# Prefetch of the next group's row addresses on the sync queue, with a re-shaped address buffer and a re-paced schedule of row fetches

A Trainium2 kernel in raw Bass, reviewed for correctness before it was run.

## The reference

~~~python
import numpy as np
import jax
import jax.numpy as jnp
def _softmax(x, axis=-1):
    return jax.nn.softmax(x, axis=axis)
def _gelu(x):
    return jax.nn.gelu(x, approximate=True)
def _silu(x):
    return jax.nn.silu(x)
def _sigmoid(x):
    return jax.nn.sigmoid(x)
def _layernorm(x, axis=-1, eps=1e-05):
    m = jnp.mean(x, axis=axis, keepdims=True)
    v = jnp.var(x, axis=axis, keepdims=True)
    return (x - m) / jnp.sqrt(v + eps)
def _scatter_add(tgt, idx, src, axis=0):
    return tgt.at[idx].add(src)
def _segment_sum(src, seg, n):
    return jax.ops.segment_sum(src, seg, n)
kernel_name = 'mk_gps_d1_gnn_r8_b07dec'
def setup_inputs(seed: int=0):
    np.random.seed(seed)
    _w = jnp.asarray
    def _rec_inputs():
        import jax
        import jax.numpy as jnp
        _gk = jax.random.key(seed)
        x = -0.0003713 + 1 * jax.random.normal(jax.random.fold_in(_gk, 1), (6250, 256), jnp.float32)
        _s = jax.random.randint(jax.random.fold_in(_gk, 2), (100000,), 0, 6250, jnp.int32)
        _d = jax.random.randint(jax.random.fold_in(_gk, 3), (100000,), 0, 6250, jnp.int32)
        _loop = jnp.arange(6250, dtype=jnp.int32)
        src = jnp.concatenate([_s, _d, _loop])
        dst = jnp.concatenate([_d, _s, _loop])
        _o = jnp.argsort(dst, stable=True)
        src = src[_o]
        dst = dst[_o]
        edge_type_8 = jax.random.randint(jax.random.fold_in(_gk, 12), (206250,), 0, 8, jnp.int32)
        return (x, src, dst, edge_type_8)
    x, src, dst, edge_type_8 = _rec_inputs()
    def _L0_gnn_setup():
        import jax, jax.numpy as jnp
        import numpy as np
        N_NODES = 6250
        N_EDGES = 37500
        N_REL = 8
        D = 256
        N_LAYERS = 3
        def _rgcn_layer(x, W, root, bias, src, dst, seg):
            agg = jax.ops.segment_sum(x[src], seg, num_segments=N_REL * N_NODES)
            agg = agg.reshape(N_REL, N_NODES, -1)
            return jnp.einsum('rnd,rde->ne', agg, W) + x @ root + bias
        key = jax.random.key(seed)
        k1, k2, k3, k4, k5 = jax.random.split(key, 5)
        x = jax.random.normal(k1, (N_NODES, D), dtype=jnp.float32)
        scale = 1.0 / np.sqrt(D)
        weights = jax.random.normal(k2, (N_LAYERS, N_REL, D, D), dtype=jnp.float32) * scale
        roots = jax.random.normal(k3, (N_LAYERS, D, D), dtype=jnp.float32) * scale
        biases = jnp.zeros((N_LAYERS, D), dtype=jnp.float32)
        edge_index = jax.random.randint(k4, (2, N_EDGES), 0, N_NODES, dtype=jnp.int64)
        edge_type = jax.random.randint(k5, (N_EDGES,), 0, N_REL, dtype=jnp.int64)
        return {'x': x, 'weights': weights, 'roots': roots, 'biases': biases, 'edge_index': edge_index, 'edge_type': edge_type}
    _L0_gnn_all = _L0_gnn_setup()
    _L0_gnn_in = {k: v for k, v in _L0_gnn_all.items() if k in ('weights', 'roots', 'biases')}
    del _L0_gnn_all
    def _L0_mix_setup():
        import jax, jax.numpy as jnp
        import numpy as np
        B, N, C = (8, 1024, 256)
        HEADS, DH, KR = (8, 32, 4)
        INNER = HEADS * DH
        FF = 4 * C
        EPS = 1e-05
        def layernorm(x, g, b):
            mu = jnp.mean(x, axis=-1, keepdims=True)
            var = jnp.mean((x - mu) ** 2, axis=-1, keepdims=True)
            return (x - mu) * jax.lax.rsqrt(var + EPS) * g + b
        key = jax.random.key(seed)
        ks = jax.random.split(key, 16)
        s = 0.02
        return {'x': jax.random.normal(ks[0], (B, N, C), jnp.float32), 'ln1_g': jnp.ones((C,), jnp.float32), 'ln1_b': jnp.zeros((C,), jnp.float32), 'Wx': jax.random.normal(ks[1], (C, INNER), jnp.float32) * s, 'bx': jnp.zeros((INNER,), jnp.float32), 'Wq': jax.random.normal(ks[2], (DH, KR), jnp.float32) * s, 'Wk': jax.random.normal(ks[3], (DH, KR), jnp.float32) * s, 'Wv': jax.random.normal(ks[4], (DH, DH), jnp.float32) * s, 'Wo': jax.random.normal(ks[5], (INNER, C), jnp.float32) * s, 'bo': jnp.zeros((C,), jnp.float32), 'ln2_g': jnp.ones((C,), jnp.float32), 'ln2_b': jnp.zeros((C,), jnp.float32), 'W1': jax.random.normal(ks[6], (C, FF), jnp.float32) * s, 'b1': jnp.zeros((FF,), jnp.float32), 'W2': jax.random.normal(ks[7], (FF, C), jnp.float32) * s, 'b2': jnp.zeros((C,), jnp.float32)}
    _L0_mix_all = _L0_mix_setup()
    _L0_mix_in = {k: v for k, v in _L0_mix_all.items() if k in ('ln1_g', 'ln1_b', 'Wx', 'bx', 'Wq', 'Wk', 'Wv', 'Wo', 'bo', 'ln2_g', 'ln2_b', 'W1', 'b1', 'W2', 'b2')}
    del _L0_mix_all
    def _L0_ffn_setup():
        import jax, jax.numpy as jnp
        import numpy as np
        NUM_EXPERTS = 8
        TOP_K = 2
        B, S, D = (8, 1024, 256)
        def _moe(tokens, router_w, w1, b1, w2, b2):
            N = tokens.shape[0]
            E = router_w.shape[0]
            logits = tokens.astype(jnp.float32) @ router_w.astype(jnp.float32).T
            probs = jax.nn.softmax(logits, axis=-1)
            rw, re = jax.lax.top_k(probs, TOP_K)
            if TOP_K > 1:
                rw = rw / jnp.maximum(rw.sum(-1, keepdims=True), 1e-12)
            rw = rw.astype(tokens.dtype)
            combine = jnp.zeros((N, E), tokens.dtype).at[jnp.arange(N)[:, None], re].set(rw)
            out = tokens
            for e in range(E):
                h = jax.nn.gelu(tokens @ w1[e] + b1[e], approximate=False)
                y = h @ w2[e] + b2[e]
                out = out + combine[:, e:e + 1] * y
            return out
        key = jax.random.key(seed)
        ks = jax.random.split(key, 4)
        scale = 1.0 / np.sqrt(D).astype(np.float32)
        return {'input_embeddings': jax.random.normal(ks[0], (B, S, D), jnp.float32), 'router_w': jax.random.normal(ks[1], (NUM_EXPERTS, D), jnp.float32) * scale, 'w1': jax.random.normal(ks[2], (NUM_EXPERTS, D, D), jnp.float32) * scale, 'b1': jnp.zeros((NUM_EXPERTS, D), jnp.float32), 'w2': jax.random.normal(ks[3], (NUM_EXPERTS, D, D), jnp.float32) * scale, 'b2': jnp.zeros((NUM_EXPERTS, D), jnp.float32)}
    _L0_ffn_all = _L0_ffn_setup()
    _L0_ffn_in = {k: v for k, v in _L0_ffn_all.items() if k in ('router_w', 'w1', 'b1', 'w2', 'b2')}
    del _L0_ffn_all
    return {'x': x, 'src': src, 'dst': dst, 'edge_type_8': edge_type_8, 'L0_gnn_weights': _L0_gnn_in['weights'], 'L0_gnn_roots': _L0_gnn_in['roots'], 'L0_gnn_biases': _L0_gnn_in['biases'], 'L0_mix_ln1_g': _L0_mix_in['ln1_g'], 'L0_mix_ln1_b': _L0_mix_in['ln1_b'], 'L0_mix_Wx': _L0_mix_in['Wx'], 'L0_mix_bx': _L0_mix_in['bx'], 'L0_mix_Wq': _L0_mix_in['Wq'], 'L0_mix_Wk': _L0_mix_in['Wk'], 'L0_mix_Wv': _L0_mix_in['Wv'], 'L0_mix_Wo': _L0_mix_in['Wo'], 'L0_mix_bo': _L0_mix_in['bo'], 'L0_mix_ln2_g': _L0_mix_in['ln2_g'], 'L0_mix_ln2_b': _L0_mix_in['ln2_b'], 'L0_mix_W1': _L0_mix_in['W1'], 'L0_mix_b1': _L0_mix_in['b1'], 'L0_mix_W2': _L0_mix_in['W2'], 'L0_mix_b2': _L0_mix_in['b2'], 'L0_ffn_router_w': _L0_ffn_in['router_w'], 'L0_ffn_w1': _L0_ffn_in['w1'], 'L0_ffn_b1': _L0_ffn_in['b1'], 'L0_ffn_w2': _L0_ffn_in['w2'], 'L0_ffn_b2': _L0_ffn_in['b2']}
def reference(x, src, dst, edge_type_8, L0_gnn_weights, L0_gnn_roots, L0_gnn_biases, L0_mix_ln1_g, L0_mix_ln1_b, L0_mix_Wx, L0_mix_bx, L0_mix_Wq, L0_mix_Wk, L0_mix_Wv, L0_mix_Wo, L0_mix_bo, L0_mix_ln2_g, L0_mix_ln2_b, L0_mix_W1, L0_mix_b1, L0_mix_W2, L0_mix_b2, L0_ffn_router_w, L0_ffn_w1, L0_ffn_b1, L0_ffn_w2, L0_ffn_b2):
    import jax
    import jax.numpy as jnp
    def _L0_gnn_ref(x, weights, roots, biases, edge_index, edge_type):
        import jax, jax.numpy as jnp
        import numpy as np
        N_NODES = 6250
        N_EDGES = 37500
        N_REL = 8
        D = 256
        N_LAYERS = 3
        def _rgcn_layer(x, W, root, bias, src, dst, seg):
            agg = jax.ops.segment_sum(x[src], seg, num_segments=N_REL * N_NODES)
            agg = agg.reshape(N_REL, N_NODES, -1)
            return jnp.einsum('rnd,rde->ne', agg, W) + x @ root + bias
        src, dst = (edge_index[0], edge_index[1])
        seg = edge_type * N_NODES + dst
        h = x
        for l in range(N_LAYERS - 1):
            h = jax.nn.relu(_rgcn_layer(h, weights[l], roots[l], biases[l], src, dst, seg))
        h = jax.nn.sigmoid(_rgcn_layer(h, weights[-1], roots[-1], biases[-1], src, dst, seg))
        return h
    def _L0_mix_ref(x, ln1_g, ln1_b, Wx, bx, Wq, Wk, Wv, Wo, bo, ln2_g, ln2_b, W1, b1, W2, b2):
        import jax, jax.numpy as jnp
        import numpy as np
        B, N, C = (8, 1024, 256)
        HEADS, DH, KR = (8, 32, 4)
        INNER = HEADS * DH
        FF = 4 * C
        EPS = 1e-05
        def layernorm(x, g, b):
            mu = jnp.mean(x, axis=-1, keepdims=True)
            var = jnp.mean((x - mu) ** 2, axis=-1, keepdims=True)
            return (x - mu) * jax.lax.rsqrt(var + EPS) * g + b
        b, n, c = x.shape
        h = layernorm(x, ln1_g, ln1_b)
        xm = h @ Wx + bx
        xm = xm.reshape(b, n, HEADS, DH).transpose(0, 2, 1, 3)
        q = jax.nn.softmax(xm @ Wq, axis=-1)
        k = jax.nn.softmax(xm @ Wk, axis=-2)
        v = xm @ Wv
        kv = jnp.einsum('bhnr,bhnd->bhrd', k, v)
        qkv = jnp.einsum('bhnr,bhrd->bhnd', q, kv)
        attn = qkv.transpose(0, 2, 1, 3).reshape(b, n, INNER) @ Wo + bo
        fx = attn + x
        h2 = layernorm(fx, ln2_g, ln2_b)
        m = jax.nn.gelu(h2 @ W1 + b1, approximate=False) @ W2 + b2
        return m + fx
    def _L0_ffn_ref(input_embeddings, router_w, w1, b1, w2, b2):
        import jax, jax.numpy as jnp
        import numpy as np
        NUM_EXPERTS = 8
        TOP_K = 2
        B, S, D = (8, 1024, 256)
        def _moe(tokens, router_w, w1, b1, w2, b2):
            N = tokens.shape[0]
            E = router_w.shape[0]
            logits = tokens.astype(jnp.float32) @ router_w.astype(jnp.float32).T
            probs = jax.nn.softmax(logits, axis=-1)
            rw, re = jax.lax.top_k(probs, TOP_K)
            if TOP_K > 1:
                rw = rw / jnp.maximum(rw.sum(-1, keepdims=True), 1e-12)
            rw = rw.astype(tokens.dtype)
            combine = jnp.zeros((N, E), tokens.dtype).at[jnp.arange(N)[:, None], re].set(rw)
            out = tokens
            for e in range(E):
                h = jax.nn.gelu(tokens @ w1[e] + b1[e], approximate=False)
                y = h @ w2[e] + b2[e]
                out = out + combine[:, e:e + 1] * y
            return out
        b, s, d = input_embeddings.shape
        tokens = input_embeddings.reshape(b * s, d)
        return _moe(tokens, router_w, w1, b1, w2, b2).reshape(b, s, d)
    edge_index = jnp.stack([src, dst])
    xn = _layernorm(x, axis=-1)
    x = x + _L0_gnn_ref(xn, L0_gnn_weights, L0_gnn_roots, L0_gnn_biases, edge_index, edge_type_8) + _L0_mix_ref(xn[None], L0_mix_ln1_g, L0_mix_ln1_b, L0_mix_Wx, L0_mix_bx, L0_mix_Wq, L0_mix_Wk, L0_mix_Wv, L0_mix_Wo, L0_mix_bo, L0_mix_ln2_g, L0_mix_ln2_b, L0_mix_W1, L0_mix_b1, L0_mix_W2, L0_mix_b2)[0]
    x = x + _L0_ffn_ref(_layernorm(x, axis=-1)[None], L0_ffn_router_w, L0_ffn_w1, L0_ffn_b1, L0_ffn_w2, L0_ffn_b2)[0]
    return x
_drawn_inputs = setup_inputs
def setup_inputs(seed=0):
    import zlib
    import numpy as np
    out = dict(_drawn_inputs(seed))
    spreads = {'L0_gnn_biases': (0.0, 0.763),
     'L0_mix_ln1_g': (1.0, 0.6),
     'L0_mix_ln1_b': (0.0, 0.8),
     'L0_mix_bx': (0.0, 0.8),
     'L0_mix_bo': (0.0, 0.567),
     'L0_mix_ln2_g': (1.0, 0.6),
     'L0_mix_ln2_b': (0.0, 2.0),
     'L0_mix_b1': (0.0, 1.262),
     'L0_mix_b2': (0.0, 0.527),
     'L0_ffn_b1': (0.0, 0.499),
     'L0_ffn_b2': (0.0, 0.335)}
    factors = {'L0_mix_Wx': 8.0, 'L0_mix_Wq': 8.0, 'L0_mix_Wk': 8.0, 'L0_mix_Wv': 8.0, 'L0_mix_Wo': 8.0}
    for name, (base, spread) in spreads.items():
        noise = np.random.default_rng([zlib.crc32(name.encode()), seed]).standard_normal(out[name].shape)
        drawn = base * np.exp(spread * noise) if base else spread * noise
        out[name] = jnp.asarray(drawn.astype(out[name].dtype))
    for name, factor in factors.items():
        out[name] = (out[name] * factor).astype(out[name].dtype)
    return out
~~~

## The kernel before

This version passed the check below.

Parts that the change does not touch are left out, as marked.

~~~python
import numpy as np
import concourse.bass as bass
from concourse import mybir
from concourse.alu_op_type import AluOpType as ALU
from contextlib import ExitStack
FP32 = mybir.dt.float32
I32 = mybir.dt.int32
U32 = mybir.dt.uint32
U8 = mybir.dt.uint8
ACT = mybir.ActivationFunctionType
AX = mybir.AxisListType
EPS = 1e-5
WIN = 125
WIN_A = 112
TILE = 128
TILES = 4
RING = 8
STATIC = 7
FIRST = 3
HALF = 2
LN1 = 5
TURNS = 2
OWN_TILES = 1
ROWS_A_HALF = 5
ROWS_A_LOAD = 16
def gps_program(nc, t):
    nodes, D = t["x"].shape
    edges = t["src"].shape[0]
    R = t["L0_gnn_weights"].shape[1]
    ROWS = R + 1
    K = D // 128
    NW = nodes // WIN
    assert nodes % WIN == 0 and NW % 2 == 0 and NW % LN1 == 0
    body_edges = TILE * TILES * RING
    BODIES = -(-edges // body_edges)
    CHUNKS = BODIES * RING
    UNITS = CHUNKS
    FILLED = -(-edges // (TILE * TILES))
    LAST_CHUNKS = FILLED - (BODIES - 1) * RING
    NT = CHUNKS * TILES
    TB = -(-NT // 128)
    full_tiles = edges // TILE
    rest = edges - full_tiles * TILE
    full_blocks = full_tiles // 128
    last_rows = full_tiles - full_blocks * 128
    H, DH = 8, 32
    KR = t["L0_mix_Wq"].shape[1]
    HK = H * KR
    FF = t["L0_mix_W1"].shape[1]
    FJ = FF // 128
    E = t["L0_ffn_w1"].shape[0]
    PADDED = 1 << 20
    GROUP = TURNS * RING
    GROUPS = (BODIES - 1) // TURNS
    OWN = GROUP - 1
    OWN_ROWS = OWN_TILES * TILE
    FETCHES = -(-OWN_ROWS // ROWS_A_HALF)
    COPY_AT = 2 * GROUP - 4
    assert FETCHES <= COPY_AT - 1 and 1 <= OWN_TILES <= TILES and TURNS > 1
    assert GROUPS * TURNS == BODIES - 1
    OWN_IN_HALF = [max(0, min(HALF, OWN_TILES - TILES + (h + 1) * HALF)) for h in range(TILES // HALF)]
    ROW_BYTES = 4 * D
    assert nodes * R * ROW_BYTES < 1 << 31 and ROW_BYTES & (ROW_BYTES - 1) == 0
    QK = 4 * KR
    BDW = 2 * QK + 128
    table = [nc.dram_tensor(f"table{l}", [nodes * R, D], FP32).ap() for l in range(3)]
    table_nodes = [a.rearrange("(n r) d -> n (r d)", r=R) for a in table]
    base_dram = [nc.dram_tensor(f"base{l}", [nodes, D], FP32).ap() for l in (1, 2)]
    xn_dram = nc.dram_tensor("xn_scratch", [nodes, D], FP32).ap()
    res_dram = nc.dram_tensor("res_scratch", [nodes, D], FP32).ap()
    own_rows = nc.dram_tensor("own_rows", [GROUPS, OWN_ROWS], I32).ap()
    with ExitStack() as ctx:
        ctx.enter_context(nc.allow_non_contiguous_dma(reason="a few vectors go to a feature a partition"))
        def sb(name, shape, dt=FP32):
            return ctx.enter_context(nc.sbuf_tensor(name, shape, dt))
        def sem(name):
            return ctx.enter_context(nc.semaphore(name))
        ident = sb("ident", [128, 128])
        iota_win = sb("iota_win", [128, 2 * WIN])
        win_base = sb("win_base", [128, NW])
        neg_half = sb("neg_half", [WIN, 1])
        zero_col = sb("zero_col", [128, 1])
        act_warm = sb("act_warm", [128, 1])
        ones_row = sb("ones_row", [HK, WIN])
        head_mask = sb("head_mask", [HK, D])
        iota_e = sb("iota_e", [WIN, E])
        gather_idx = sb("gather_idx", [128, TB * 128], I32)
        targets = sb("targets", [128, TB * 128])
        ring = sb("ring", [128, RING * TILES * D])
        own_tiles = sb("own_tiles", [TILE, OWN_TILES * D])
        rows_now = sb("rows_now", [1, OWN_ROWS], I32)
        onehot = [sb(f"onehot{i}", [128, TILES, WIN]) for i in range(STATIC)]
        onehot_more = [sb(f"onehot_more{i}", [128, HALF, WIN]) for i in range(2)]
        W = sb("W", [128, K, ROWS * D])
        bias_bc = sb("bias_bc", [WIN, 3, D])
        y_stage = [sb(f"y_stage{i}", [WIN, ROWS * D]) for i in range(2)]
        x_in = [sb(f"x_in{i}", [WIN, D]) for i in range(2)]
        xn_rows = [sb(f"xn_in{i}", [128, D]) for i in range(2)]
        xn_in = [a[0:WIN, :] for a in xn_rows]
        base_in = [sb(f"base_in{i}", [WIN, D]) for i in range(2)]
        hT_rows = [sb(f"hT{i}", [128, K, 128]) for i in range(2)]
        hT = [a[:, :, 0:WIN] for a in hT_rows]
        h_sum = sb("h_sum", [WIN, D])
        xhat = sb("xhat", [WIN, D])
        xhatT = sb("xhatT", [128, K, WIN])
        xnT = sb("xnT", [128, K, WIN])
        x_bufs = [*x_in, *base_in]
        stats = sb("stats", [WIN, 6])
        mv = sb("mv", [WIN, 2])
        stats0 = sb("stats0", [WIN, 6])
        mv0 = [sb(f"mv0_{i}", [WIN, 2]) for i in range(2)]
        rstd = [sb(f"rstd{i}", [WIN, 1]) for i in range(2)]
        ln1_mv = sb("ln1_mv", [WIN, NW, 2])
        ln1_scale = sb("ln1_scale", [WIN, NW])
        ln1_shift = sb("ln1_shift", [WIN, NW])
        Wx = sb("Wx", [128, K, D])
        Wo = sb("Wo", [128, K, D])
        Wqkv = sb("Wqkv", [128, BDW])
        NV = 5 * K + FJ + 2 * E * K
        vectors = sb("vectors", [128, NV])
        cols = vectors[:, 0:5 * K].rearrange("p (i k) -> p i k", k=K)
        b1_col = vectors[:, 5 * K:5 * K + FJ]
        b1e = vectors[:, 5 * K + FJ:5 * K + FJ + E * K].rearrange("p (e k) -> p e k", k=K)
# ... lines 124 to 128 left out
        VW = D + 1
# ... lines 130 to 149 left out
        GB = FJ // K
# ... lines 151 to 168 left out
        NB_INTS = NW + 3
        LAST, MORE, PASSES, FREES = 0, NW, 2 * NW, 2 * NW + 1
        bounds = sb("bounds", [1, 2 * NW + 2], I32)
        bounds_f = sb("bounds_f", [NW, 8])
        bounds_row = qk_all[0:1, :, :].rearrange("p a b -> p (a b)")[:, 0:7 * NB_INTS].rearrange("p (i n) -> p i n", i=7)
        PREP = TB * 128
        prep_i = big[:, 0:PREP].bitcast(I32)
        prep_f = big[:, PREP:2 * PREP]
        prep_d = big[:, 2 * PREP:3 * PREP].bitcast(I32)
        prep_df = big[:, 3 * PREP:4 * PREP]
        prep_t = big[:, 4 * PREP:5 * PREP].bitcast(I32)
        assert 5 * PREP <= big_cols
        SP_ = max(n for n in range(1, 129) if edges % n == 0)
        ordC = edges // SP_
        assert 3 * ordC <= RING * TILES * D
        order_a = ring[:, 0:ordC].bitcast(I32)
        order_b = ring[:, ordC:2 * ordC].bitcast(I32)
        order_c = ring[:, 2 * ordC:3 * ordC]
        order_cnt = sb("order_cnt", [128, 1])
# ... lines 188 to 191 left out
        def ps(name, shape):
            return ctx.enter_context(nc.psum_tensor(name, shape, FP32))
# ... lines 194 to 237 left out
        table_stored = [sem(f"table_stored{i}") for i in range(2)]
        gathered = [[sem(f"gathered{s}_{h}") for h in range(TILES // HALF)] for s in range(RING)]
        halves_ready = sem("halves_ready")
        rows_whole = sem("rows_whole")
        rows_kept = sem("rows_kept")
        rows_read = sem("rows_read")
        rows_landed = sem("rows_landed")
        own_landed = sem("own_landed")
# ... lines 246 to 295 left out
        def spread_rows(n):
            cuts = [0, n - n % 16, n - n % 4, n]
            return [(p0, p1) for p0, p1 in zip(cuts, cuts[1:]) if p1 > p0]
        EDGE_DMAS = (3 if full_blocks else 2) * 3 + len(spread_rows(SP_)) + len(spread_rows(SP_ - 1)) + 1
        N_MIX = 3 + 5 + 3 + 2 + 4 * 3 + 1
        def apart(eng):
            eng.sem_inc(waits_apart, 1)
        def stored_before(phase, turn, parity=0):
            whole = 32 if phase == 0 else 48
            earlier = (32 + 48 * (phase - 1)) * (NW // 2) if phase else 0
            return earlier + turn * whole + (4 * 16 * phase if parity else 0)
        S_CHAIN, P2_CHAIN, P3_CHAIN, R_CHAIN = 3, 15, 13, 9
        block = ctx.enter_context(nc.Block())
        def read_int(eng, at, top):
            ap = bounds[0:1, bass.ds(at, 1)] if not isinstance(at, int) else bounds[0:1, at:at + 1]
            return eng.value_load(ap, min_val=0, max_val=top)
        PREP_AT, ROWS_AT = 10, 11
        BOUNDS_AT = ROWS_AT + TB + 2
        LAST_TOP = (UNITS - 1) * NW
        MORE_TOP = 3 * NW * UNITS + 1
        def window(w):
            return (w, w % 2, w // 2)
        def products_before(phase, w):
            return w * 4 if phase == 0 else 4 * NW + ((phase - 1) * NW + w) * 5
        def dve_blocks_before(phase, w):
            return w if phase == 0 else NW + ((phase - 1) * NW + w) * 2
        def windows(eng, body, tail):
            last = None
# ... lines 324 to 328 left out
        ORDERS = [(1, 0, 2, 3)] + [(1, 0, 4, 2, 3)] * 2
        BANK = [(ps_y[0], ps_y[1], ps_b, ps_c)] + [(ps_y[0], ps_y[1], ps_y[0], ps_y[1], ps_y[1])] * 2
        @block.sync
        def _(sp):
# ... lines 333 to 340 left out
            for i, (name, dst) in enumerate((("src", prep_i), ("edge_type_8", prep_t), ("dst", prep_d))):
# ... lines 342 to 344 left out
                if full_blocks:
                    sp.dma_start(v[:, 0:full_blocks, :], a[0:full_blocks * 128 * TILE]
                                 .rearrange("(b p f) -> p b f", p=128, f=TILE)).then_inc(edges_loaded, 16)
                sp.dma_start(v[0:last_rows, full_blocks, :],
                             a[full_blocks * 128 * TILE:full_tiles * TILE]
                             .rearrange("(p f) -> p f", f=TILE)).then_inc(edges_loaded, 16)
                sp.dma_start(v[last_rows:last_rows + 1, full_blocks, 0:rest],
                             a[full_tiles * TILE:edges].rearrange("(p f) -> p f", p=1)).then_inc(edges_loaded, 16)
            a = t["dst"]
            behind_block(4)
# ... lines 355 to 361 left out
            sp.dma_start(order_b[SP_ - 1:SP_, 0:ordC - 1], a[1 + (SP_ - 1) * ordC:edges]
                         .rearrange("(p f) -> p f", p=1)).then_inc(edges_loaded, 16)
            sp.wait_ge(consts_made, 5)
            n_mix = 0
            def mix(dst, src):
                nonlocal n_mix
                n_mix += 1
                if n_mix % 2:
                    behind_block(5 + n_mix // 2)
                sp.dma_start(dst, src).then_inc(mix_loaded, 16)
            mix(root0, t["L0_gnn_roots"][0].rearrange("(k p) e -> p k e", p=128))
            mix(Wx[:, :, :], t["L0_mix_Wx"].rearrange("(k p) e -> p k e", p=128))
            mix(Wo[:, :, :], t["L0_mix_Wo"].rearrange("(k p) e -> p k e", p=128))
            for i, name in enumerate(("ln1_g", "ln1_b", "bx", "ln2_g", "ln2_b")):
                mix(vector_rows[i * K:(i + 1) * K, :], t["L0_mix_" + name].rearrange("(k p) -> k p", p=128))
            at = 5 * K + FJ
            mix(vector_rows[5 * K:at, :], t["L0_mix_b1"].rearrange("(j p) -> j p", p=128))
            mix(vector_rows[at:at + E * K, :], t["L0_ffn_b1"].rearrange("e (k p) -> (e k) p", p=128))
            mix(vector_rows[at + E * K:NV, :], t["L0_ffn_router_w"].rearrange("e (k p) -> (e k) p", p=128))
            mix(mix_bc[:, 0, :], t["L0_mix_bo"].unsqueeze(0).broadcast_to([WIN, D]))
            mix(mix_bc[:, 1, :], t["L0_mix_b2"].unsqueeze(0).broadcast_to([WIN, D]))
            for j in range(4):
                mix(Wqkv[j * DH:(j + 1) * DH, j * KR:(j + 1) * KR], t["L0_mix_Wq"])
                mix(Wqkv[j * DH:(j + 1) * DH, QK + j * KR:QK + (j + 1) * KR], t["L0_mix_Wk"])
                mix(Wqkv[j * DH:(j + 1) * DH, 2 * QK + j * DH:2 * QK + (j + 1) * DH], t["L0_mix_Wv"])
            mix(b2e[:, :], t["L0_ffn_b2"])
            assert n_mix == N_MIX
            for l in range(3):
                behind_block(24 + 2 * l)
                sp.dma_start(bias_bc[:, l, :], t["L0_gnn_biases"][l:l + 1, :].broadcast_to([WIN, D])
                              ).then_inc(gnn_bias_loaded, 16)
            sp.wait_ge(rows_whole, 1)
            for g in range(GROUPS):
                tile = (g * GROUP + OWN + 1) * TILES - OWN_TILES
                b, p = tile // 128, tile % 128
                sp.dma_start(own_rows[g:g + 1, :].rearrange("o (j r) -> (o j) r", j=OWN_TILES),
                             prep_t[p:p + OWN_TILES, b * 128:(b + 1) * 128]).then_inc(rows_kept, 16)
            sp.wait_ge(rows_kept, 16 * GROUPS)
            sp.wait_ge(bounds_done, 1)
            passes = read_int(sp, PASSES, NW)
            at_byte = [sp.alloc_register(f"at_byte{i}") for i in range(ROWS_A_LOAD)]
            table_bytes = [a.rearrange("(o n) d -> o (n d)", o=1).bitcast(U8) for a in table]
            def fetch_row(l, r):
                if r % ROWS_A_LOAD == 0:
                    sp.load(at_byte, rows_now[0:1, r:r + ROWS_A_LOAD])
                byte = bass.RuntimeValue.of_register_unchecked(at_byte[r % ROWS_A_LOAD]
                                                               ).with_bounds(min_val=0, max_val=(nodes * R - 1) * ROW_BYTES)
                j, p = r // TILE, r % TILE
                sp.dma_start(own_tiles[p:p + 1, j * D:(j + 1) * D].bitcast(U8),
                             table_bytes[l][:, bass.ds(byte, ROW_BYTES)]).then_inc(rows_landed, 16)
            def own_to_ring(chunk):
                sp.wait_ge(rows_landed, 16 * OWN_ROWS)
                sp.sem_clear(rows_landed)
                sp.wait_ge(slots_free, chunk + 1)
                c = (OWN % RING + 1) * TILES
                sp.dma_start(ring[:, (c - OWN_TILES) * D:c * D], own_tiles[:, :]).then_inc(own_landed, 16)
            for l in range(3):
                for i in range(2):
                    sp.wait_ge(table_stored[i], stored_before(l + 1, 0, i))
                with sp.Fori(0, passes) as p:
                    round_ = sp.snap(passes * l + p)
                    before = [sp.snap(round_ * (of_slot * 16 * HALF) + 16 * HALF) for of_slot in (BODIES, BODIES - 1)]
                    chunks = sp.snap(round_ * CHUNKS)
                    before_fewer = [sp.snap(round_ * ((BODIES - 1) * 16 * HALF - 16 * own * GROUPS) + 16 * HALF)
                                    for own in OWN_IN_HALF]
                    with sp.Fori(0, GROUPS) as group:
                        sp.dma_start(rows_now[:, :], own_rows[bass.ds(group, 1), :]).then_inc(rows_read, 16)
                        done = sp.snap((round_ * GROUPS + group) * 16 + 16)
                        sp.wait_ge(rows_read, done)
                        at = 0
                        for turn in range(TURNS):
                            landed = [sp.snap(group * (TURNS * 16 * HALF) + n + turn * (16 * HALF)) for n in before]
                            own = turn == TURNS - 1
                            fewer = [sp.snap(group * (TURNS * 16 * HALF - 16 * n) + b + (turn * 16 * HALF - 16 * n * own))
                                     for n, b in zip(OWN_IN_HALF, before_fewer)]
                            for s in range(RING):
                                for h in range(TILES // HALF):
                                    if s == OWN % RING and OWN_IN_HALF[h]:
                                        sp.wait_ge(gathered[s][h], fewer[h])
                                        if own:
                                            sp.wait_ge(own_landed, done)
                                    else:
                                        sp.wait_ge(gathered[s][h], landed[s >= LAST_CHUNKS])
                                    sp.sem_inc(halves_ready, 1)
                                    for r in range(at * ROWS_A_HALF, min((at + 1) * ROWS_A_HALF, OWN_ROWS)):
                                        fetch_row(l, r)
                                    at += 1
                                    if at == COPY_AT:
                                        own_to_ring(sp.snap(group * GROUP + chunks + OWN))
                    for s in range(RING):
                        for h in range(TILES // HALF):
                            if s < LAST_CHUNKS:
                                sp.wait_ge(gathered[s][h], sp.snap(before[0] + (BODIES - 1) * 16 * HALF))
                            sp.sem_inc(halves_ready, 1)
        @block.gpsimd
        def _(pool):
            lo = full_blocks * 128
            nc.gpsimd.memset(prep_i[:, lo:TB * 128], 0)
            nc.gpsimd.memset(prep_t[:, lo:TB * 128], 0)
            nc.gpsimd.memset(order_b[:, ordC - 1:ordC], PADDED)
            nc.gpsimd.memset(prep_d[:, lo:TB * 128], PADDED).then_inc(prep_zeroed, 1)
            nc.gpsimd.memset(ident[:], 1.0).then_inc(consts_made, 1)
            pool.wait_ge(consts_made, 1)
            nc.gpsimd.affine_select(out=ident[:], in_=ident[:], compare_op=ALU.is_equal, fill=0.0,
                                    base=0, pattern=[[-1, 128]], channel_multiplier=1).then_inc(consts_made, 1)
            nc.gpsimd.iota(iota_win[:, :], pattern=[[1, 2 * WIN]], base=0, channel_multiplier=0,
                           allow_small_or_imprecise_dtypes=True)
            nc.gpsimd.iota(win_base[:, :], pattern=[[WIN, NW]], base=0, channel_multiplier=0,
                           allow_small_or_imprecise_dtypes=True)
            nc.gpsimd.iota(iota_e[:, :], pattern=[[1, E]], base=0, channel_multiplier=0,
                           allow_small_or_imprecise_dtypes=True)
            nc.gpsimd.iota(thresholds[:, :], pattern=[[0, 1]], base=WIN, channel_multiplier=WIN,
                           allow_small_or_imprecise_dtypes=True)
            nc.gpsimd.memset(neg_half[:], -0.5)
            for i in range(2):
                nc.gpsimd.memset(xn_rows[i][:, :], 0.0)
            nc.gpsimd.memset(zero_col[:], 0.0)
            nc.gpsimd.memset(ones_row[:], 1.0)
            nc.gpsimd.memset(ones_col[:], 1.0)
            nc.gpsimd.memset(Wqkv[:], 0.0)
            nc.gpsimd.memset(head_mask[:], 1.0).then_inc(consts_made, 1)
            pool.wait_ge(consts_made, 3)
# ... lines 484 to 505 left out
            for l in range(3):
                for i in range(2):
                    pool.wait_ge(table_stored[i], stored_before(l + 1, 0, i))
                with pool.Fori(0, passes) as p:
                    before = pool.snap((passes * l + p) * CHUNKS)
                    for chunk in range(CHUNKS):
                        s = chunk % RING
# ... lines 513 to 515 left out
                        apart(pool)
                        for j in range(TILES):
                            if chunk < GROUPS * GROUP and chunk % GROUP == OWN and j >= TILES - OWN_TILES:
                                continue
                            c = s * TILES + j
                            tile = chunk * TILES + j
                            n = min(TILE, edges - tile * TILE)
                            assert n > 0
                            nc.gpsimd.indirect_dma_start(
                                ring[0:n, c * D:(c + 1) * D], None, table[l],
                                bass.IndirectOffsetOnAxis(ap=gather_idx[0:n, tile:tile + 1].bitcast(U32), axis=0)
                                ).then_inc(gathered[s][j // HALF], 16)
        @block.scalar
        def _(act):
            def evac_y(phase, win, blocks):
                w, parity, turn = win
                T = w + phase * NW
# ... lines 533 to 538 left out
            def store_y(phase, win):
                w, parity, _ = win
                T = w + phase * NW
                act.wait_ge(y_evac_act, T * 3 + 3)
                act.wait_ge(y_evac_dve, dve_blocks_before(phase, w + 1))
                for p0, p1 in ((0, WIN_A), (WIN_A, WIN)):
                    act.dma_start(table_nodes[phase][bass.ds(w * WIN + p0, p1 - p0), :],
                                  y_stage[parity][p0:p1, 0:R * D]).then_inc(table_stored[parity], 16)
                if phase:
# ... lines 548 to 576 left out
            def rows(a, w):
                return a[bass.ds(w * WIN, WIN), :]
            def load_W(l):
                for k in range(K):
# ... lines 581 to 619 left out
            def phase1(cur, prev):
# ... lines 621 to 626 left out
                nc.scalar.activation(xhat[:, :], xn_in[parity][:, :], ACT.Identity,
                                     scale=ln1_scale[:, bass.ds(w, 1)],
                                     bias=ln1_shift[:, bass.ds(w, 1)]).then_inc(xhat_ready, 1)
                if prev:
                    copy_hT(1, prev, ACT.Relu)
# ... lines 632 to 645 left out
            def projections(w):
# ... lines 647 to 651 left out
                act.wait_ge(qkv_done, w + 1)
                nc.scalar.copy(v_all[:, bass.ds(w, 1), 0:D].rearrange("p w (c d) -> p (w c) d", c=K),
                               ps_c[0:WIN, 0:K * BDW].rearrange("p (c d) -> p c d", c=K)[:, :, 2 * QK:BDW]
                               ).then_inc(v_copied, 1)
# ... lines 656 to 676 left out
            def copy_q(w):
                nc.scalar.copy(q_cur[:, :].rearrange("p (c j) -> p c j", c=K),
                               qk_all[:, bass.ds(w * K, K), 0:QK]).then_inc(q_ready, 1)
            copy_q(0)
            def phase2(cur, prev):
# ... lines 682 to 794 left out
        def _(dve):
# ... lines 796 to 806 left out
            def rsqrt(chain, done, var):
# ... lines 808 to 810 left out
                chain(nc.vector.tensor_scalar(v, var, EPS, None, ALU.add), done)
                chain(nc.vector.tensor_scalar(bits.bitcast(I32), v.bitcast(I32), 1, None,
                                              ALU.logical_shift_right), done)
                chain(nc.vector.tensor_scalar(y.bitcast(I32), bits.bitcast(I32), -1.0, float(0x5F3759DF),
                                              ALU.mult, ALU.add), done)
                for _ in range(3):
# ... lines 817 to 845 left out
            def regular_case():
# ... lines 847 to 854 left out
                once(nc.vector.tensor_scalar(more_of, more_of, float(1 - STATIC), None, ALU.add))
                once(nc.vector.tensor_reduce(fewest, more_of, axis=AX.X, op=ALU.min))
                once(nc.vector.tensor_scalar(fewest, fewest, 1.0, None, ALU.is_lt))
                once(nc.vector.tensor_tensor(general, general, fewest, ALU.max))
                once(nc.vector.tensor_scalar(regular, general, -1.0, 1.0, ALU.mult, ALU.add))
            def unit_tables():
# ... lines 861 to 865 left out
                once(nc.vector.tensor_scalar(frees, general, float(NW - left), float(left), ALU.mult, ALU.add))
                for at, values, whole in ((LAST, last_units, all_last), (MORE, more_of, all_more)):
                    once(nc.vector.tensor_scalar(values, values, regular, None, ALU.mult))
                    nc.vector.scalar_tensor_tensor(out=bounds[0:1, at:at + NW], in0=whole, scalar=general,
                                                   in1=values, op0=ALU.mult, op1=ALU.add)
                nc.vector.tensor_copy(bounds[0:1, PASSES:PASSES + 2], row[:, 5, 0:2]).then_inc(bounds_done, 1)
# ... lines 872 to 936 left out
            dve.reg_mov(done, 1)
            frees_left = dve.snap(read_int(dve, FREES, NW))
            def whole_number(reg, top):
                return dve.snap(reg, min_val=0, max_val=top)
            def onehots(out, n, nodes, col, count):
                return nc.vector.tensor_tensor(
                    out, targets[:, bass.ds(col, count)].unsqueeze(2).broadcast_to([128, count, n]),
                    nodes.unsqueeze(1).broadcast_to([128, count, n]), ALU.is_equal)
            def set_nodes(w):
                nc.vector.tensor_scalar(ps_out[1 - w % 2][:, D:D + 2 * WIN], iota_win[:, :], win_base[:, w:w + 1], None,
                                        ALU.add).then_inc(nodes_moved, 1)
            def unit(l, w, i):
# ... lines 949 to 951 left out
                if i == STATIC - 1:
                    pos = dve.snap(read_int(dve, LAST + w, LAST_TOP))
                    dve.reg_mov(start, pos)
                else:
                    pos = dve.snap(whole_number(start, LAST_TOP) + i)
                col = dve.snap((pos % UNITS) * TILES)
                if k >= STATIC:
                    dve.wait_ge(onehot_used, k - (STATIC - 1))
# ... lines 960 to 962 left out
                onehots(onehot[i][:, :, :], WIN, nodes_next[(w - 1) % 2] if ahead else nodes_now[w % 2], col,
                        TILES).then_inc(onehot_ready, 1)
            def more_units(l, w):
                first = dve.snap(whole_number(start, LAST_TOP) + (STATIC - 1))
                with dve.Fori(first, dve.snap(first + read_int(dve, MORE + w, UNITS))) as pos:
                    n = whole_number(done, MORE_TOP)
                    col = dve.snap((pos % UNITS) * TILES)
                    for h in range(2):
                        dve.wait_ge(more_used[h], n)
                        apart(dve)
                        onehots(onehot_more[h][:, :, :], WIN, nodes_now[w % 2],
                                dve.snap(col + h * HALF), HALF).then_inc(more_ready[h], 1)
                    dve.reg_mov(done, dve.snap(n + 1))
            def summing(l, w):
                if l:
# ... lines 978 to 988 left out
            def layer(l, body, tail):
                def units(w):
                    def step(*which):
                        for i in which:
                            unit(l, w, i)
                            if i == STATIC - 1 and w + 1 < NW:
                                first_units(w + 1)
                    return step
                def first_units(w):
                    for i in range(FIRST):
# ... lines 999 to 1001 left out
                for w in range(NW):
                    prev = window(w - 1) if w else None
                    if prev:
                        summing(l, w - 1)
                        set_nodes(w)
                    body(window(w), prev, units(w))
                summing(l, NW - 1)
                tail(window(NW - 1))
            def free_rest():
                with dve.Fori(0, frees_left) as _:
                    dve.sem_inc(slots_free, 1)
            def phase1(cur, prev, step):
                w = cur[0]
                step(3, 4, 5)
                if prev:
                    evac_y(1, prev, 1)
                step(6)
                if prev:
                    evac_y(1, prev, 4)
                if w < NW - 1:
                    take_qk(w)
            def take_qk(w):
                dve.wait_ge(qkv_done, w + 1)
                dve.wait_ge(v_copied, w + 1)
                nc.vector.tensor_copy(qk_all[:, w * K:(w + 1) * K, :],
                                      ps_c[0:WIN, 0:K * BDW].rearrange("p (c d) -> p c d", c=K)[:, :, 0:2 * QK]
                                      ).then_inc(qk_copied, 1)
            def phase1_tail(win):
                evac_y(1, win)
                free_rest()
                layer_begun(1)
                take_qk(win[0])
            dve.wait_ge(rows_kept, 16 * GROUPS)
            nc.vector.memset(v_all[:, :, D:VW], 1.0)
            layer(0, phase1, phase1_tail)
            dve.wait_ge(qk_copied, NW)
            dve.wait_ge(v_copied, NW)
            q4 = qk_all[:, :, 0:QK].rearrange("p n (h r) -> p n h r", r=KR)
            qmax_b = qk_max[:, :, :].unsqueeze(3).broadcast_to([WIN, NW * K, 4, KR])
            once(nc.vector.tensor_reduce(qk_max[:, :, :], q4, axis=AX.X, op=ALU.max))
            nc.vector.tensor_tensor(q4, q4, qmax_b, ALU.subtract).then_inc(mid_dve, 1)
            k_by_col = qk_all[:, :, QK:2 * QK].rearrange("p (w c) j -> p c j w", c=K)
            nc.vector.tensor_reduce(kmax_part[:, :].rearrange("p (c j) -> p c j", c=K), k_by_col,
                                    axis=AX.X, op=ALU.max).then_inc(mid_ops, 1)
            dve.wait_ge(mid_pe, 1)
            once(nc.vector.tensor_reduce(kmax[:, :], ps_a[0:HK, 0:WIN], axis=AX.X, op=ALU.max))
            nc.vector.tensor_scalar(kdiag[:, :], ident[0:HK, 0:HK], kmax[:, :], None, ALU.mult).then_inc(mid_ops, 1)
            dve.wait_ge(mid_pe, 2)
            kb = ps_b[0:WIN, 0:HK].rearrange("p (c j) -> p c j", c=K)
            for c in range(K):
                last = nc.vector.tensor_tensor(
                    kexp[:, :, c * QK:(c + 1) * QK],
                    qk_all[:, :, QK:2 * QK].rearrange("p (w c) j -> p w c j", c=K)[:, :, c, :],
                    kb[:, c, :].unsqueeze(1).broadcast_to([WIN, NW, QK]), ALU.subtract)
            last.then_inc(mid_dve, 1)
            dve.wait_ge(mid_act, 1)
            once(nc.vector.tensor_reduce(qk_sum[:, :, :], q4, axis=AX.X, op=ALU.add))
            once(nc.vector.reciprocal(qk_sum[:, :, :], qk_sum[:, :, :]))
            nc.vector.tensor_tensor(q4, q4, qk_sum[:, :, :].unsqueeze(3).broadcast_to([WIN, NW * K, 4, KR]),
                                    ALU.mult).then_inc(mid_dve, 1)
            dve.wait_ge(mid_pe, 3)
            once(nc.vector.reciprocal(kv_recip[:, :], ps_c[0:HK, D:VW]))
            once(nc.vector.tensor_scalar(kv_scaled[:, :], ps_c[0:HK, 0:D], kv_recip[:, :], None, ALU.mult))
            nc.vector.tensor_tensor(kv[:, :], kv_scaled[:, :], head_mask[:, :], ALU.mult).then_inc(mid_ops, 1)
            dve.wait_ge(mid_pe, 4)
# ... lines 1067 to 1113 left out
            def layer_out(cur):
# ... lines 1115 to 1130 left out
                chain(nc.vector.tensor_tensor(acc[parity][:, :], fx[:, :], xhat[:, :], ALU.add), done)
                return chain.n
            def largest_logit(win):
                dve.wait_ge(logits_done, win[0] + 1)
# ... lines 1135 to 1201 left out
        def _(pe):
# ... lines 1203 to 1218 left out
            def firsts_to_blocks():
                pe.wait_ge(prep_ev, 2 * TB)
                firsts = targets[0:1, 0:NT].rearrange("p (c j) -> p c j", j=TILES)[:, :, 0]
                nc.tensor.matmul(ps_a[0:NW, 0:UNITS], ones_row[0:1, 0:NW], firsts, start=True,
                                 stop=True).then_inc(firsts_spread, 1)
# ... lines 1224 to 1228 left out
            def transform(phase, win, src):
                T = win[0] + phase * NW
# ... lines 1231 to 1235 left out
            def products(phase, win, blocks=None):
                w, parity, _ = win
                T = w + phase * NW
# ... lines 1239 to 1274 left out
            pe.reg_mov(done, 1)
            passes = pe.snap(read_int(pe, PASSES, NW))
            landed = None
            def whole_number(reg, top):
                return pe.snap(reg, min_val=0, max_val=top)
            def add_tile(w, lhsT, slot, j, first=False, last=False):
                return nc.tensor.matmul(ps_out[w % 2][0:WIN, 0:D], lhsT,
                                        ring[:, bass.ds(slot + j * D, D)], start=first, stop=last)
            def unit(l, w, i):
                last = i == STATIC - 1
                if last:
                    pe.reg_mov(start, read_int(pe, LAST + w, LAST_TOP))
                k = (l * NW + w) * STATIC + i
                pos = pe.snap(whole_number(start, LAST_TOP) + (0 if last else i))
                slot = pe.snap((pos % RING) * (TILES * D))
                if i == 0 and l * NW + w >= 2:
                    pe.wait_ge(summed, l * NW + w - 1)
                pe.wait_ge(onehot_ready, k + (FIRST if i == 0 else 1))
                for j in range(TILES):
                    if j % HALF == 0:
                        pe.wait_ge(halves_ready, pos * (TILES // HALF) + landed + j // HALF)
                    mm = add_tile(w, onehot[i][:, j, :], slot, j, i == 0 and j == 0, last and j == TILES - 1)
                    if i and j == 0:
                        mm.then_inc(slots_free, 1)
                mm.then_inc(onehot_used, 1)
            def more_units(l, w):
                first = pe.snap(whole_number(start, LAST_TOP) + (STATIC - 1))
                with pe.Fori(first, pe.snap(first + read_int(pe, MORE + w, UNITS))) as pos:
                    n = whole_number(done, MORE_TOP)
                    slot = pe.snap((pos % RING) * (TILES * D))
                    for h in range(2):
                        pe.wait_ge(halves_ready, pos * (TILES // HALF) + landed + h)
                        pe.wait_ge(more_ready[h], n)
                        for j in range(HALF):
# ... lines 1309 to 1311 left out
                        mm.then_inc(more_used[h], 1)
                    pe.reg_mov(done, pe.snap(n + 1))
            def layer_begun(l):
                nonlocal landed
                landed = pe.snap(passes * (l * CHUNKS * (TILES // HALF)) + 1)
                pe.reg_mov(start, 0)
            def layer(l, body, tail, done=0):
# ... lines 1319 to 1556 left out
            PARTS_BEHIND = {3: (0,), 4: (1, 2), 5: (3, 4), 6: (5,)}
# ... lines 1558 to 1573 left out
_OUT = "out_0_dram"
def kernel(**inputs):
# ... lines 1576 to 1579 left out
    for name, value in inputs.items():
        a = np.ascontiguousarray(value)
        arrays[f"in_{name}_dram"] = a
        t[name] = nc.dram_tensor(f"in_{name}_dram", a.shape, mybir.dt.from_np(a.dtype), kind="ExternalInput").ap()
    t["out"] = nc.dram_tensor(_OUT, arrays["in_x_dram"].shape, FP32, kind="ExternalOutput").ap()
    gps_program(nc, t)
    r = run_bass_kernel_spmd(nc, [arrays], core_ids=[0])
    return r.results[0][_OUT]
~~~

## The change

The sync engine fetches one tile of table rows per group itself, using byte offsets that it loads into registers from `rows_now`. The change takes the wait for those offsets off the start of each group: the offsets of group g+1 are read as soon as the last row of group g has been fetched, and only the first group of a pass reads its own up front. `own_rows` gets one more row so that the last prefetch of a pass stays in bounds. `rows_now` becomes four lines of 32 offsets, and the 128 fetches are spread evenly over 25 half-chunks.

~~~diff
--- before.py
+++ after.py
@@ -20,10 +20,12 @@
 HALF = 2
 LN1 = 5
 TURNS = 2
 OWN_TILES = 1
-ROWS_A_HALF = 5
+FETCHES = 25
+COPY_AHEAD = 4
 ROWS_A_LOAD = 16
+ROWS_A_LINE = 32
 def gps_program(nc, t):
     nodes, D = t["x"].shape
     edges = t["src"].shape[0]
     R = t["L0_gnn_weights"].shape[1]
@@ -53,10 +55,9 @@
     GROUP = TURNS * RING
     GROUPS = (BODIES - 1) // TURNS
     OWN = GROUP - 1
     OWN_ROWS = OWN_TILES * TILE
-    FETCHES = -(-OWN_ROWS // ROWS_A_HALF)
-    COPY_AT = 2 * GROUP - 4
+    COPY_AT = 2 * GROUP - COPY_AHEAD
     assert FETCHES <= COPY_AT - 1 and 1 <= OWN_TILES <= TILES and TURNS > 1
     assert GROUPS * TURNS == BODIES - 1
     OWN_IN_HALF = [max(0, min(HALF, OWN_TILES - TILES + (h + 1) * HALF)) for h in range(TILES // HALF)]
     ROW_BYTES = 4 * D
@@ -67,9 +68,9 @@
     table_nodes = [a.rearrange("(n r) d -> n (r d)", r=R) for a in table]
     base_dram = [nc.dram_tensor(f"base{l}", [nodes, D], FP32).ap() for l in (1, 2)]
     xn_dram = nc.dram_tensor("xn_scratch", [nodes, D], FP32).ap()
     res_dram = nc.dram_tensor("res_scratch", [nodes, D], FP32).ap()
-    own_rows = nc.dram_tensor("own_rows", [GROUPS, OWN_ROWS], I32).ap()
+    own_rows = nc.dram_tensor("own_rows", [GROUPS + 1, OWN_ROWS], I32).ap()
     with ExitStack() as ctx:
         ctx.enter_context(nc.allow_non_contiguous_dma(reason="a few vectors go to a feature a partition"))
         def sb(name, shape, dt=FP32):
             return ctx.enter_context(nc.sbuf_tensor(name, shape, dt))
@@ -87,9 +88,9 @@
         gather_idx = sb("gather_idx", [128, TB * 128], I32)
         targets = sb("targets", [128, TB * 128])
         ring = sb("ring", [128, RING * TILES * D])
         own_tiles = sb("own_tiles", [TILE, OWN_TILES * D])
-        rows_now = sb("rows_now", [1, OWN_ROWS], I32)
+        rows_now = sb("rows_now", [OWN_ROWS // ROWS_A_LINE, ROWS_A_LINE], I32)
         onehot = [sb(f"onehot{i}", [128, TILES, WIN]) for i in range(STATIC)]
         onehot_more = [sb(f"onehot_more{i}", [128, HALF, WIN]) for i in range(2)]
         W = sb("W", [128, K, ROWS * D])
         bias_bc = sb("bias_bc", [WIN, 3, D])
@@ -390,26 +391,32 @@
                 behind_block(24 + 2 * l)
                 sp.dma_start(bias_bc[:, l, :], t["L0_gnn_biases"][l:l + 1, :].broadcast_to([WIN, D])
                               ).then_inc(gnn_bias_loaded, 16)
             sp.wait_ge(rows_whole, 1)
-            for g in range(GROUPS):
-                tile = (g * GROUP + OWN + 1) * TILES - OWN_TILES
+            for g in range(GROUPS + 1):
+                tile = (g % GROUPS * GROUP + OWN + 1) * TILES - OWN_TILES
                 b, p = tile // 128, tile % 128
                 sp.dma_start(own_rows[g:g + 1, :].rearrange("o (j r) -> (o j) r", j=OWN_TILES),
                              prep_t[p:p + OWN_TILES, b * 128:(b + 1) * 128]).then_inc(rows_kept, 16)
-            sp.wait_ge(rows_kept, 16 * GROUPS)
+            sp.wait_ge(rows_kept, 16 * (GROUPS + 1))
             sp.wait_ge(bounds_done, 1)
             passes = read_int(sp, PASSES, NW)
             at_byte = [sp.alloc_register(f"at_byte{i}") for i in range(ROWS_A_LOAD)]
             table_bytes = [a.rearrange("(o n) d -> o (n d)", o=1).bitcast(U8) for a in table]
             def fetch_row(l, r):
-                if r % ROWS_A_LOAD == 0:
-                    sp.load(at_byte, rows_now[0:1, r:r + ROWS_A_LOAD])
+                j, p = r // TILE, r % TILE
+                line, at = r // ROWS_A_LINE, r % ROWS_A_LINE
+                if at % ROWS_A_LOAD == 0:
+                    sp.load(at_byte, rows_now[line:line + 1, at:at + ROWS_A_LOAD])
                 byte = bass.RuntimeValue.of_register_unchecked(at_byte[r % ROWS_A_LOAD]
                                                                ).with_bounds(min_val=0, max_val=(nodes * R - 1) * ROW_BYTES)
-                j, p = r // TILE, r % TILE
                 sp.dma_start(own_tiles[p:p + 1, j * D:(j + 1) * D].bitcast(U8),
                              table_bytes[l][:, bass.ds(byte, ROW_BYTES)]).then_inc(rows_landed, 16)
+            def rows_before(at):
+                return min(at, FETCHES) * OWN_ROWS // FETCHES
+            def read_rows(group):
+                sp.dma_start(rows_now[:, :], own_rows[bass.ds(group, 1), :].rearrange("o (j r) -> (o j) r", r=ROWS_A_LINE)
+                             ).then_inc(rows_read, 16)
             def own_to_ring(chunk):
                 sp.wait_ge(rows_landed, 16 * OWN_ROWS)
                 sp.sem_clear(rows_landed)
                 sp.wait_ge(slots_free, chunk + 1)
@@ -423,12 +430,12 @@
                     before = [sp.snap(round_ * (of_slot * 16 * HALF) + 16 * HALF) for of_slot in (BODIES, BODIES - 1)]
                     chunks = sp.snap(round_ * CHUNKS)
                     before_fewer = [sp.snap(round_ * ((BODIES - 1) * 16 * HALF - 16 * own * GROUPS) + 16 * HALF)
                                     for own in OWN_IN_HALF]
+                    read_rows(0)
                     with sp.Fori(0, GROUPS) as group:
-                        sp.dma_start(rows_now[:, :], own_rows[bass.ds(group, 1), :]).then_inc(rows_read, 16)
+                        sp.wait_ge(rows_read, sp.snap((round_ * (GROUPS + 1) + group) * 16 + 16))
                         done = sp.snap((round_ * GROUPS + group) * 16 + 16)
-                        sp.wait_ge(rows_read, done)
                         at = 0
                         for turn in range(TURNS):
                             landed = [sp.snap(group * (TURNS * 16 * HALF) + n + turn * (16 * HALF)) for n in before]
                             own = turn == TURNS - 1
@@ -442,13 +449,15 @@
                                             sp.wait_ge(own_landed, done)
                                     else:
                                         sp.wait_ge(gathered[s][h], landed[s >= LAST_CHUNKS])
                                     sp.sem_inc(halves_ready, 1)
-                                    for r in range(at * ROWS_A_HALF, min((at + 1) * ROWS_A_HALF, OWN_ROWS)):
+                                    for r in range(rows_before(at), rows_before(at + 1)):
                                         fetch_row(l, r)
                                     at += 1
                                     if at == COPY_AT:
                                         own_to_ring(sp.snap(group * GROUP + chunks + OWN))
+                                    if at == FETCHES:
+                                        read_rows(sp.snap(group + 1))
                     for s in range(RING):
                         for h in range(TILES // HALF):
                             if s < LAST_CHUNKS:
                                 sp.wait_ge(gathered[s][h], sp.snap(before[0] + (BODIES - 1) * 16 * HALF))
@@ -1030,9 +1039,9 @@
                 evac_y(1, win)
                 free_rest()
                 layer_begun(1)
                 take_qk(win[0])
-            dve.wait_ge(rows_kept, 16 * GROUPS)
+            dve.wait_ge(rows_kept, 16 * (GROUPS + 1))
             nc.vector.memset(v_all[:, :, D:VW], 1.0)
             layer(0, phase1, phase1_tail)
             dve.wait_ge(qk_copied, NW)
             dve.wait_ge(v_copied, NW)
~~~

## The check

The check is the build for the chip, then a run in the instruction-level simulator with its race detector on. The run must end, and the outputs must be finite and agree with the reference within bounds. The ways it can end:

A. it passes
B. a data race: two accesses to the same memory (SBUF, PSUM or DRAM) that nothing orders, a PSUM bank conflict among them
C. a semaphore race: a wait that different increments can meet, or an increment or clear that is not ordered with a wait and can change what the wait sees
D. deadlock or hang: instructions wait on each other for ever, whether the build finds the cycle, the simulator stops, or the run times out
E. NaN or inf turns up in an output or on the way
F. wrong values: finite, but they differ from the reference by more than the check allows
G. a read of memory that was never written or still holds another tile's data, or an access out of bounds
H. the build refuses the kernel: no space, an operand or instruction that the hardware rules do not allow, or a check of the builder such as low-precision accumulation
I. the chip stops the program with an error

## The review, before the run

Sizes: 206250 edges give BODIES = 51, CHUNKS = 408, GROUP = 16, GROUPS = 25, OWN_ROWS = 128 and COPY_AT = 28. There is one round per layer in the regular case, so three rounds.

**`rows_now`: writes by DMA, reads by `sp.load`.**
- Landing before the load: at group g, the reads issued so far number `round_*26 + g + 1`. The wait is `(round_ * (GROUPS + 1) + group) * 16 + 16`. It needs every issued read to land, so no other increment can stand in. Safe.
- Load before overwrite: `read_rows(sp.snap(group + 1))` runs at `at == FETCHES`, after `rows_before(25) = 128` rows. All eight loads precede it in SP program order. The old version relied on the same order. Safe.
- Write against write: inside a pass, the wait at the top of the next group separates consecutive reads. At the end of a pass nothing does. Group 24 issues `read_rows(25)`, the 26th read of the round, and the Fori then ends.
  - The next round, which is the next layer in the regular case, runs `read_rows(0)` before any wait on `rows_read`. The first such wait is for 27*16 = 432, after that second write has been issued.
  - SP's waits in between are on `rows_landed`, `slots_free`, `own_landed`, `gathered` and `table_stored`. None is raised by the 26th read.
  - Both DMAs write all of `rows_now`. They share SP's queue, but the Trainium skill's DMA page says that a shared queue or engine does not order two DMAs' writes; only a wait on the completion semaphore does.
  - The bytes are identical, because the extra row comes from `g % GROUPS` = 0, and in time they are far apart. Values therefore cannot go wrong, but the two writes are still unordered. The old loop waited after every read and had no such pair.

**`own_rows`.** There are 26 rows, and `group + 1` reaches at most 25. Row 25 copies tile 63, as row 0 does. The SP and DVE waits shown both moved to `16 * (GROUPS + 1)`, so `prep_t` is still released only after all copies. Safe.

**Layout.** `(o j) r` with r=32 puts row r at line r//32, column r%32, and the load uses the same split. `at % 16 == 0` holds exactly when `r % 16 == 0`, so `at_byte[r % 16]` matches. Loads now start at partitions 0 to 3 instead of only 0; no code shown forbids that. `rows_now` falls from 512 to 128 bytes per partition.

**Row pacing.** `rows_before` is monotone, starts at 0 and ends at 128 for at = 25. Each row is fetched once, before COPY_AT = 28, and the assert 25 <= 27 holds.

**`own_tiles`.** The next group's fetches come after `sp.wait_ge(own_landed, done)` at the last half of the group. `done` still counts GROUPS copies per round, as it should. `rows_landed` reaches 2048 and is cleared after the wait. Safe.

**Deadlock.** The copy point and its `slots_free` wait have not moved. The prefetch waits for nothing. The end of a round leaves one read unwaited, but it does complete.

**Semaphore range.** The general case gives at most 150*26*16 = 62400 for `rows_read`. That is close to the previous 60000, and no limit appears in the code.

**Registers and build.** There are two more snapped values per layer on SP. A dynamic row slice followed by `rearrange` only merges a size-1 dim. Small risk.

**Numerics.** Unchanged; the same rows reach the same partitions.

The least trusted place is `read_rows(0)` at the head of each pass, following the unwaited prefetch of the pass before. A wait for `round_*(GROUPS+1)*16` before it, or dropping the last prefetch, would close the gap. It passes only if the detector takes same-queue DMAs as ordered or looks only at overlap in time.

Chances: A 0.27, B 0.62, C 0.03, D 0.02, E 0.005, F 0.01, G 0.015, H 0.025, I 0.005.
Forecast: B

## The result

The version failed with a semaphore race.

~~~text
SemaphoreRace: The program ends on core 0 but no engine of the core is ordered after these semaphore increments. Wait for each on core 0 before the program ends (a plain Pool drain also waits for Pool's own DMAs):
  semaphore $167 rows_read: SP (I-1029) (incremented it to 1248)
~~~

## The repair

A later version passed the same check. Against the failing version:

~~~diff
--- before.py
+++ after.py
@@ -451,18 +451,19 @@
                                         sp.wait_ge(gathered[s][h], landed[s >= LAST_CHUNKS])
                                     sp.sem_inc(halves_ready, 1)
                                     for r in range(rows_before(at), rows_before(at + 1)):
                                         fetch_row(l, r)
                                     at += 1
                                     if at == COPY_AT:
                                         own_to_ring(sp.snap(group * GROUP + chunks + OWN))
                                     if at == FETCHES:
                                         read_rows(sp.snap(group + 1))
+                    sp.wait_ge(rows_read, sp.snap((round_ + 1) * ((GROUPS + 1) * 16)))
                     for s in range(RING):
                         for h in range(TILES // HALF):
                             if s < LAST_CHUNKS:
                                 sp.wait_ge(gathered[s][h], sp.snap(before[0] + (BODIES - 1) * 16 * HALF))
                             sp.sem_inc(halves_ready, 1)
         @block.gpsimd
         def _(pool):
             lo = full_blocks * 128
             nc.gpsimd.memset(prep_i[:, lo:TB * 128], 0)
~~~

## Why

**The fault.** The changed loop issues one address read more per round than it waits for. `read_rows(0)` runs before the group loop. Then `if at == FETCHES: read_rows(sp.snap(group + 1))` runs in every group, the last included.

With 206250 edges, BODIES is 51 and GROUPS is 25, so a round issues 1 + 25 = 26 reads. Each is a DMA with `.then_inc(rows_read, 16)`.

The only wait on `rows_read` in the printed code is at the top of a group: `sp.wait_ge(rows_read, sp.snap((round_ * (GROUPS + 1) + group) * 16 + 16))`. In the last group, 24, it asks for `round_*416 + 400`, which is the 25th read of the round. The 26th is issued later in that same group and the loop ends without a wait for it.

**From there to the message.** After round 0 the counter goes to 416 with no wait of its own. Round 1 then issues its `read_rows(0)` and waits for 432, which needs all 27 reads, so the increment to 416 is covered late. Likewise the wait for 848 in round 2 covers the increment to 832.

Round 2 has no successor. Its last wait is 2 × 416 + 400 = 1232, and its 26th read raises the counter to 78 × 16 = 1248. That is the value in the tool's line: "SP (I-1029) (incremented it to 1248)". It is the only increment listed, which fits three rounds, one for each layer. Nothing waits for 1248, so "no engine of the core is ordered after these semaphore increments".

The old loop issued and waited once per group: `sp.wait_ge(rows_read, done)` directly followed each read.

**The repair.** One line does it: `sp.wait_ge(rows_read, sp.snap((round_ + 1) * ((GROUPS + 1) * 16)))`, after the group loop and inside the pass loop. It asks for 416, 832 and 1248 in rounds 0, 1 and 2, which is every read issued so far. The last prefetch of the program now has a waiter.

This is a cure and not only a silencing: the wait is for the completion of the very DMA that was left open. It also places round r's last write of `rows_now` before the `read_rows(0)` of round r+1. Until then those two writes to the same bytes had no direct wait on `rows_read` between them.

**What has nothing to do with it.** The `[4, 32]` shape of `rows_now`, `rows_before`, the 25 fetch steps, the 26th row of `own_rows` and the `16 * (GROUPS + 1)` waits on `rows_kept` all stay in the version that passes.

**Another way (not run).** Issuing the prefetch only while another group follows, with the wait at the top of a group counting `GROUPS` reads per round instead of `GROUPS + 1`, would leave no unwaited read, and the extra row of `own_rows` would not be needed. With the old count kept, round 1 would wait for a read that is never issued.

**Not settled.** The tool reported no data race on the two writes of `rows_now` across rounds. Whether it holds them ordered by the queue or by other waits, or would report them in another run, is not shown.

## On a chip

Harm looks unlikely here. The Trainium skill's DMA page says that a DMA's semaphore increment lands only after every earlier write of the same SDMA engine; in the last group SP issues the 128-partition `own_to_ring` copy (all 16 engines by that page's rule) after the open prefetch and waits for `own_landed`, so the prefetch should have landed by then. This rests on that page and the code's order, with no chip run; a last DMA with no such later wait could still be in flight when the program ends.

## The review in hindsight

The review found the right DMA. It wrote "Group 24 issues `read_rows(25)`, the 26th read of the round, and the Fori then ends" and named as its least trusted place the `read_rows(0)` "following the unwaited prefetch of the pass before". It chose another letter because it looked only forward to the next round, at two writes of `rows_now`.

The gap shows in its deadlock paragraph: "The end of a round leaves one read unwaited, but it does complete." That is right as to deadlock, but the review did not go on to ask who waits in the last round, which has no next group. Its own numbers answer that: three rounds of 26 reads raise `rows_read` to 1248, while the largest wait is (2 × 26 + 24) × 16 + 16 = 1232. No wait on `rows_read` in the printed code covers that last increment, and the tool found nothing else that does. The semaphore race got 0.03.

Its first remedy shows the same gap. A wait for `round_*(GROUPS+1)*16` before `read_rows(0)` asks for 0, 416 and 832, and would have left 1248 unwaited. Its second, dropping the last prefetch, would have closed it if the wait then counted `GROUPS` reads per round (not run).

The data-race claim was also too firm. It noted that none of SP's waits in between "is raised by the 26th read", which is so, and went on to "the two writes are still unordered"; yet the `own_landed` wait follows a later 16-engine copy on the same queue, and the DMA page's rule on strongly ordered semaphore writes bears on that.

## What to carry to other kernels

When a load is moved ahead of its use, count issues against waits for the whole program and compare the final semaphore value with the largest value any wait asks for. A prefetch issued in the last trip has no next trip to wait for it. A later round's wait may cover the leftovers of earlier rounds, so test the last round by itself. Put the closing wait after the loop rather than before the next round's first load, or do not issue the last prefetch and lower the counts in the waits to match.
